# Two graph layers with nucleus attention, then masked edge attention

A Trainium2 kernel in raw Bass, and a series of changes to it. Each change is traced through the code, then its result is given.

`phase_h` normalizes `x`, writes its ReLU into `hb` with a column of ones, and builds split float16 queries and keys in `qs`, `kh2` and `kl2`. `layer_step` runs twice. For groups of three 128-row tiles TensorE forms logits, ScalarE exponentiates them, VectorE and ScalarE search a nucleus threshold in 19 bisection steps, and the cut rows are transposed and multiplied with `a_op`. Beside this, `sweep` multiplies 104 pieces of `adjT` from the rotating `slab` slots with `s_op` in the two `psS` banks; in the first step strip matmuls also put column sums into the same bank, and `swept` on ScalarE copies the results out. `phase_between`, `phase_mid` and `phase_edges` combine these sums and apply the final attention; inside each `nc.Block()` counted semaphores order the engines.

## The inputs

The reference program's inputs, by name, type and shape:

~~~text
x: float32 [3327, 256]
adj: float32 [3327, 3327]
L0_gnn_W1: float32 [256, 64]
L0_gnn_W2: float32 [64, 64]
L0_gnn_W3: float32 [256, 64]
L0_gnn_U1: float32 [2, 256, 256]
L0_gnn_U2: float32 [2, 256, 256]
L0_gnn_U3: float32 [2, 256, 256]
L0_gnn_gamma: float32 [256]
L0_gnn_beta: float32 [256]
L1_gnn_weight: float32 [256, 256]
L1_gnn_bias: float32 [256]
L1_gnn_node_w: float32 [256, 1]
L1_gnn_edge_w: float32 [256, 256]
~~~

## The kernel

This version passes the check below. Parts that the changes do not touch are left out, as marked.

~~~python
from contextlib import ExitStack
import numpy as np
import concourse.bass as bass
from concourse import mybir
ALU = mybir.AluOpType
ACT = mybir.ActivationFunctionType
F32 = mybir.dt.float32
F16 = mybir.dt.float16
BF16 = mybir.dt.bfloat16
AX = mybir.AxisListType
P = 128
N = 3327
NT = -(-N // P)
NPAD = NT * P
D = 256
DA = 64
KC = D // P
HALF = NT // 2
CH = 512
NCH = -(-N // CH)
NPAIR = NT // 2
GRP = 4
NGRP = -(-NT // GRP)
EPS = 1e-5
P_NUC = 0.9
NEG_BIG = -9000000000000000.0
BISECT = 19
LOG_STEP = 8.0
LEAST = 0.9 * (1 - P_NUC) / N
HROW = D + 1 + NT
TRIPLES = -(-NT // 3)
BEATS = 2 * BISECT + 2
MARGIN = 2.0 ** -19
PIECES = (0, 7, 14, 20, 26)
NPIECE = len(PIECES) - 1
class Own:
    def __init__(self, eng, sem):
        self.eng, self.sem, self.base, self.n = eng, sem, 0, 0
    def start(self, base):
        self.base, self.n = base, 0
    def link(self, ins):
        self.n += 1
        ins.then_inc(self.sem, 1)
        self.eng.wait_ge(self.sem, self.base + self.n)
def chunk_width(c):
    return min(CH, N - c * CH)
def group_blocks(q):
    return range(GRP * q, min(GRP * q + GRP, NT))
def program(nc, x, adjT, adjR, W1T, W2, W3, U1, U2, U3, gamma, beta, weight, bias, node_w, edge_w, ident_in, out):
    with ExitStack() as ctx:
        def scratch(name, shape):
            return nc.dram_tensor(name, shape, F32, kind="Internal").ap()
# ... lines 53 to 57 left out
        psum = [ctx.enter_context(nc.psum_tensor(f"bank{b}", [P, CH], F32)) for b in range(8)]
        def sb_in(stack):
            return lambda name, shape, dt: stack.enter_context(nc.sbuf_tensor(name, shape, dt))
        def sem(name):
            return ctx.enter_context(nc.semaphore(name))
# ... lines 63 to 70 left out
        def normalize(own, act_in, act_out, v, sq, mean, var, root, inv, tmp):
# ... lines 72 to 76 left out
            own.link(nc.vector.tensor_reduce(var[:], sq[:], AX.X, ALU.add))
            nc.vector.tensor_scalar(var[:], var[:], 1.0 / D, EPS, ALU.mult, ALU.add).then_inc(act_in, 1)
            own.eng.wait_ge(act_in, 2)
            own.eng.wait_ge(act_out, 2)
# ... lines 81 to 88 left out
            nc.scalar.activation(sq[:], v[:], ACT.Square).then_inc(act_out, 1)
            act.wait_ge(act_in, 2)
            nc.scalar.activation(root[:], var[:], ACT.Sqrt).then_inc(act_out, 1)
        with ExitStack() as l0:
            sb0 = sb_in(l0)
            qs = sb0("qs", [P, NPAD], F16)
            kh2 = sb0("kh2", [P, NPAD], F16)
            kl2 = sb0("kl2", [P, NPAD], F16)
            wq2 = sb0("wq2", [P, KC, P], F32)
            wk2 = sb0("wk2", [P, KC, P], F32)
            with ExitStack() as s0:
                sbs = sb_in(s0)
                hb = sbs("hb", [P, NT, HROW], F32)
                phase_h(nc, sem, psum, sb_in, locals())
                layer_step(nc, sem, psum, sb_in, 0, qs, kh2, kl2, adjT, ident, hb, hb,
                           sx_d[0], xa_d[0], rsum, csum, adjR)
            with ExitStack() as s1:
                sbs = sb_in(s1)
                x2 = sbs("x2", [P, NT, 2 * D], F32)
                xab = sbs("xab", [P, NT, D], F32)
                phase_between(nc, sem, psum, sb_in, locals())
                layer_step(nc, sem, psum, sb_in, 1, qs, kh2, kl2, adjT, ident, x2, xab,
                           sx_d[1], xa_d[1], rsum, csum)
        with ExitStack() as l1:
            sb1 = sb_in(l1)
            hth = sb1("hth", [P, KC, NPAD], F16)
            htl = sb1("htl", [P, KC, NPAD], F16)
            sup = sb1("sup", [P, NT, 2 * D], F16)
            natt = sb1("natt", [P, NT], F32)
            phase_mid(nc, sem, psum, sb_in, locals())
            phase_edges(nc, sem, psum, sb_in, locals())
def phase_h(nc, sem, psum, sb_in, env):
# ... lines 121 to 123 left out
    with ExitStack() as c:
# ... lines 125 to 140 left out
        def _(sp):
            sp.dma_start(xs[:], x).then_inc(loaded, 16)
            sp.dma_start(ident[:], ident_in).then_inc(loaded, 16)
            sp.dma_start(w1t[:], W1T).then_inc(loaded, 16)
            sp.dma_start(w2[:], W2).then_inc(loaded, 16)
            for half in range(2):
                sp.dma_start(wk2[:, :, half * DA:(half + 1) * DA],
                             W3.rearrange("(c p) n -> p c n", p=P)).then_inc(loaded, 16)
            with sp.Fori(0, NPAIR) as m:
                for u in range(2):
                    sp.wait_ge(h_ready, 2 * m + u + 1)
                    sp.dma_start(h_d[bass.ds(2 * m + u, 1)].rearrange("a p d -> p (a d)"), flat(hb[:, bass.ds(2 * m + u, 1), 0:D])).then_inc(h_stored, 16)
            sp.wait_ge(h_stored, 16 * NT)
        @block.vector
        def _(dve):
            own = Own(dve, own_dve)
            dve.wait_ge(loaded, 96)
            nc.vector.memset(hb[:, :, D:D + 1], 1.0).then_inc(consts, 1)
            nc.vector.memset(hb[:, :, D + 1:HROW], 0.0).then_inc(consts, 1)
            env["normalize"](own, var_ready, root_ready, xs, sq, mean, var, root, inv, tmp)
            base = own.n
            PER = 1
            with dve.Fori(0, NPAIR) as m:
                for u in range(2):
                    t = 2 * m + u
                    own.start(base + PER * t)
                    nc.vector.tensor_scalar(flat(hb[:, bass.ds(t, 1), 0:D]), flat(xs[:, bass.ds(t, 1), :]), 0.0, None,
                                            ALU.max).then_inc(h_ready, 1)
                    cols = bass.ds(t * P, P)
                    dve.wait_ge(k_high, t + 1)
                    nc.vector.tensor_tensor(kl2[:, cols], psum[2][:, 0:P], kh2[:, cols], ALU.subtract)
                    dve.wait_ge(q_high, t + 1)
                    own.link(nc.vector.tensor_tensor(qs[DA:P, cols], psum[3][DA:P, 0:P], q16[DA:P, 0, :], ALU.subtract))
                    nc.vector.tensor_copy(qs[0:DA, cols], q16[0:DA, 0, :]).then_inc(qk_taken, 1)
        @block.scalar
        def _(act):
            act.wait_ge(w12_done, 1)
            for half in range(2):
                nc.scalar.activation(wq2[:, :, half * DA:(half + 1) * DA],
                                     psum[0][:, 0:KC * DA].rearrange("p (c n) -> p c n", c=KC), ACT.Copy).then_inc(w12_ready, 1)
            env["square_and_root"](act, var_ready, root_ready, xs, sq, var, root)
            act.sem_inc(qk_taken, 1)
            with act.Fori(0, NPAIR) as m:
                for u in range(2):
                    t = 2 * m + u
                    act.wait_ge(xt_done, t + 1)
                    nc.scalar.activation(xT[:, u], psum[1][:, 0:D].rearrange("p (c n) -> p c n", c=KC), ACT.Copy).then_inc(xt_ready, 1)
                    act.wait_ge(qk_done, t + 1)
                    nc.scalar.activation(kh2[:, bass.ds(t * P, P)], psum[2][:, 0:P], ACT.Copy).then_inc(k_high, 1)
                    act.wait_ge(qk_taken, 1 + t)
                    nc.scalar.activation(q16[:, 0, :], psum[3][:, 0:P], ACT.Copy).then_inc(q_high, 1)
        @block.tensor
        def _(pe):
            pe.wait_ge(loaded, 96)
            for k in range(KC):
                last = nc.tensor.matmul(psum[0][:, k * DA:(k + 1) * DA], w1t[:, k * P:(k + 1) * P], w2[:], start=True, stop=True)
            last.then_inc(w12_done, 1)
            pe.wait_ge(w12_ready, 2)
            pe.sem_inc(xt_ready, 1)
            for m in range(NPAIR):
                for u in range(2):
                    t = 2 * m + u
                    pe.wait_ge(h_ready, t + 1)
                    pe.wait_ge(xt_ready, 1 + t)
                    for k in range(KC):
                        last = nc.tensor.transpose(psum[1][:, k * P:(k + 1) * P], hb[:, t, k * P:(k + 1) * P], ident[:])
                    last.then_inc(xt_done, 1)
                    pe.wait_ge(xt_ready, 1 + t + 1)
                    pe.wait_ge(qk_taken, 1 + t)
                    for w, bank in ((wk2, 2), (wq2, 3)):
                        for k in range(KC):
                            last = nc.tensor.matmul(psum[bank][:, 0:P], w[:, k, :], xT[:, u, k, :], start=(k == 0), stop=(k == KC - 1))
                    last.then_inc(qk_done, 1)
def due(b, start, stop, count):
    def before(x):
        return min(max(x - start, 0), stop - start) * count // (stop - start)
    return range(before(b), before(b + 1))
def roles(g):
    return [r for r in (0, 1, 2) if 3 * g + r < NT]
def load_order(g):
    return [r for r in (2, 0, 1) if r in roles(g)]
def home(g, r):
    return 3 * (g % 2) + (r + g // 2) % 3
def rate(it):
    if it + 1 < BISECT:
        up = 2.0 ** (LOG_STEP / 2 ** (it + 1))
        return up, 1.0 / up
    return 1.0 - MARGIN, 2.0 ** (-LOG_STEP / 2 ** it) * (1.0 - MARGIN)
def layer_step(nc, sem, psum, sb_in, s, qs, kh2, kl2, adjT, ident, s_op, a_op, sx_d, xa_d, rsum, csum, adjR=None):
    SW = D * (s + 1)
    SN = SW + (1 - s)
    SX = NT if s == 0 else 0
    tag = f"s{s}_"
    NSLAB = 2 if s else 4
    psL, psT, psA, psS = psum[0:2], psum[2:4], psum[4:6], psum[6:8]
    LOADS = [(g, r) for g in range(TRIPLES) for r in load_order(g)]
    DONE = [(g, r) for g in range(TRIPLES) for r in roles(g)]
    with ExitStack() as c:
        sb = sb_in(c)
        rows = sb(tag + "rows", [P, 6, NPAD], F32)
        dump = sb(tag + "dump", [P, N], BF16)
        adump = sb(tag + "adump", [P, N], BF16)
        slab = sb(tag + "slab", [P, NSLAB, 7, P], F32)
        wT = sb(tag + "wT", [P, 2, CH], F32)
        sx_out = sb(tag + "sx_out", [P, SW], F32)
        xa_out = sb(tag + "xa_out", [P, 2, D], F32)
        mx = sb(tag + "mx", [P, 6, NCH], F32)
        nb, Z, target, mid, hit, mass, kept, rk = (
            sb(tag + n, [P, 6], F32) for n in ("nb", "Z", "target", "mid", "hit", "mass", "kept", "rk"))
        cnt, gap, base, over, sgn, fac = (sb(tag + n, [P, 1], F32) for n in ("cnt", "gap", "base", "over", "sgn", "fac"))
        mean_rate = sb(tag + "mean_rate", [P, BISECT], F32)
        if s == 0:
            strip = sb("strip", [P, 2, 7 * P], F32)
            strip_in = [sem(f"strip_in{i}") for i in range(2)]
            parts = sb("parts", [P, NT, 1 + NT], F32)
        S = {n: sem(tag + n) for n in (
            "lg_done", "lg_free", "nb_ready", "exp_done", "w_ready", "rk_ready", "tr_done", "ev_done", "ax_done",
            "acc_free", "slab_used", "sa_free", "sx_stored", "col_done", "rows_zero", "rates", "a_eval", "a_begun", "a_base", "a_over", "a_sgn", "a_fac", "a_mid", "csum_done")}
        xa_stored = [sem(f"{tag}xa_stored{i}") for i in range(2)]
        slab_in = [sem(f"{tag}slab_in{i}") for i in range(NSLAB)]
        mass_done = [sem(f"{tag}mass{r}") for r in range(2)]
        begun, mid_ready, hit_ready = ([sem(f"{tag}{n}{r}") for r in range(2)] for n in ("begun", "mid", "hit"))
        def st(t, g, r):
            k = 3 * (g % 2) + r
            return t[:, k:k + 1]
        def row(g, r):
            return rows[:, home(g, r), 0:N]
        block = c.enter_context(nc.Block())
        @block.sync
        def _(sp):
            for i in range(NPIECE * NT):
                t, p = divmod(i, NPIECE)
                n = PIECES[p + 1] - PIECES[p]
                if i >= NSLAB:
                    sp.wait_ge(S["slab_used"], i - NSLAB + 1)
                sp.dma_start(slab[:, i % NSLAB, 0:n, :], adjT[t, :, PIECES[p]:PIECES[p + 1], :]).then_inc(slab_in[i % NSLAB], 16)
                if s == 0:
                    if i >= 2:
                        sp.wait_ge(S["slab_used"], i - 1)
                    sp.dma_start(strip[:, i % 2, 0:n * P], adjR[t, :, PIECES[p] * P:PIECES[p + 1] * P]).then_inc(strip_in[i % 2], 16)
        @block.gpsimd
        def _(pool):
            for it in range(BISECT):
                up, down = rate(it)
                nc.gpsimd.memset(mean_rate[:, it:it + 1], (up + down) / 2 * (1.0 if it + 1 < BISECT else -1.0)).then_inc(S["rates"], 1)
        @block.scalar
        def _(act):
            def exponent(l):
                g, r = LOADS[l]
                act.wait_ge(S["nb_ready"], l + 1)
                nc.scalar.activation(row(g, r), row(g, r), ACT.Exp, bias=st(nb, g, r),
                                     accum_out=st(Z, g, r)).then_inc(S["exp_done"], 1)
            def begin(g):
                act.wait_ge(S["exp_done"], LOADS.index((g, 2)) + 1)
                nc.scalar.activation(st(target, g, 2), st(Z, g, 2), ACT.Copy, scale=2.0 * P_NUC).then_inc(S["a_begun"], 1)
                nc.scalar.activation(st(mid, g, 2), st(Z, g, 2), ACT.Copy, scale=-LEAST * 2.0 ** LOG_STEP).then_inc(S["a_begun"], 1)
                act.wait_ge(S["a_begun"], 2 * (g + 1))
            def sides(g, n):
                nc.scalar.activation(base[:], st(mid, g, 2), ACT.Identity, scale=float(N), bias=st(target, g, 2)).then_inc(S["a_base"], 1)
            def settle(g, it):
                n = BISECT * g + it
# ... lines 302 to 311 left out
                act.wait_ge(S["a_fac"], n + 1)
                nc.scalar.activation(st(mid, g, 2), st(mid, g, 2), ACT.Copy, scale=fac[:]).then_inc(S["a_mid"], 1)
                act.wait_ge(S["a_mid"], n + 1)
            def evacuate(n):
                w = P * len(group_blocks(n % NGRP))
                act.wait_ge(S["tr_done"], n + 1)
                if n >= 2:
                    act.wait_ge(S["ax_done"], n - 1)
                nc.scalar.activation(wT[:, n % 2, 0:w], psT[n % 2][:, 0:w], ACT.Copy).then_inc(S["ev_done"], 1)
            def attended(f):
                act.wait_ge(S["ax_done"], NGRP * (f + 1))
                act.wait_ge(S["rk_ready"], f + 1)
                if f >= 2:
                    act.wait_ge(xa_stored[f % 2], 16 * (f // 2))
                nc.scalar.activation(xa_out[:, f % 2], psA[f % 2][:, 0:D], ACT.Copy, scale=rk[:, f % 6:f % 6 + 1]).then_inc(S["acc_free"], 1)
                act.wait_ge(S["acc_free"], f + 1)
                g, r = DONE[f]
                act.dma_start(xa_d[3 * g + r], xa_out[:, f % 2]).then_inc(xa_stored[f % 2], 16)
            def swept(t):
                act.wait_ge(S["slab_used"], NPIECE * (t + 1))
                if t >= 1:
                    act.wait_ge(S["sx_stored"], 16 * t)
                if s == 0:
                    nc.scalar.activation(parts[:, t, :], psS[t % 2][:, D:SN + NT], ACT.Copy).then_inc(S["col_done"], 1)
                nc.scalar.activation(sx_out[:], psS[t % 2][:, 0:SW], ACT.Copy).then_inc(S["sa_free"], 1)
                act.wait_ge(S["sa_free"], t + 1)
                act.dma_start(sx_d[t], sx_out[:]).then_inc(S["sx_stored"], 16)
            def fill(g, b):
                if g >= 1:
                    quads = NGRP * len(roles(g - 1))
                    for n in due(b, 1, 1 + quads, quads):
                        evacuate(3 * NGRP * (g - 1) + n)
                    for n in due(b, 3, 3 + quads, quads):
                        if n % NGRP == NGRP - 1:
                            attended(3 * (g - 1) + n // NGRP)
                    if b == 2:
                        swept(3 * (g - 1) + len(roles(g - 1)) - 1)
                for k in due(b, 12, 32, 2):
                    if g < TRIPLES and k < len(roles(g)) - 1:
# ... lines 351 to 356 left out
            for l in range(3):
                exponent(l)
            act.wait_ge(S["rates"], BISECT)
            for g in range(TRIPLES):
                if 2 in roles(g):
# ... lines 362 to 380 left out
        def _(dve):
# ... lines 382 to 391 left out
            def highest(l):
                g, r = LOADS[l]
                dve.wait_ge(S["lg_free"], NCH * (l + 1))
                nc.vector.tensor_reduce(st(nb, g, r), mx[:, home(g, r)], AX.X, ALU.max, negate=True).then_inc(S["nb_ready"], 1)
            def begin(g, r):
                dve.wait_ge(S["exp_done"], LOADS.index((g, r)) + 1)
                nc.vector.tensor_scalar(st(target, g, r), st(Z, g, r), P_NUC, None, ALU.mult).then_inc(begun[r], 1)
                nc.vector.tensor_scalar(st(mid, g, r), st(Z, g, r), LEAST * 2.0 ** LOG_STEP, None, ALU.mult).then_inc(begun[r], 1)
            def evaluate(g, it, r):
                n = BISECT * g + it
                if it == 0:
                    dve.wait_ge(begun[r], 2 * (g + 1))
                else:
                    dve.wait_ge(mid_ready[r], n)
                if n + r >= 1:
                    dve.wait_ge(mass_done[1 - r], n + r)
                nc.vector.scalar_tensor_tensor(out=dump[:], in0=row(g, r), scalar=st(mid, g, r), in1=row(g, r),
                                               op0=ALU.is_gt, op1=ALU.mult, accum_out=st(mass, g, r)).then_inc(mass_done[r], 1)
            def judge(g, it, r):
                n = BISECT * g + it
                up, down = rate(it)
                dve.wait_ge(mass_done[r], n + 1)
                nc.vector.tensor_scalar(st(hit, g, r), st(mass, g, r), st(target, g, r), up - down, ALU.is_ge, ALU.mult).then_inc(hit_ready[r], 1)
            def move(g, it, r):
                n = BISECT * g + it
                dve.wait_ge(hit_ready[r], n + 1)
                nc.vector.tensor_scalar(st(mid, g, r), st(hit, g, r), rate(it)[1], st(mid, g, r), ALU.add, ALU.mult).then_inc(mid_ready[r], 1)
            def cut(g, r):
                f = 3 * g + r
                if r == 2:
                    dve.wait_ge(S["a_mid"], BISECT * (g + 1))
                else:
                    dve.wait_ge(mid_ready[r], BISECT * (g + 1))
                nc.vector.scalar_tensor_tensor(out=row(g, r), in0=row(g, r), scalar=st(mid, g, r), in1=row(g, r),
                                               op0=ALU.is_gt, op1=ALU.mult,
                                               accum_out=kept[:, f % 6:f % 6 + 1]).then_inc(S["w_ready"], 1)
            def scale(f):
                dve.wait_ge(S["w_ready"], f + 1)
                if f >= 6:
                    dve.wait_ge(S["acc_free"], f - 5)
                nc.vector.reciprocal(rk[:, f % 6:f % 6 + 1], kept[:, f % 6:f % 6 + 1]).then_inc(S["rk_ready"], 1)
            nc.vector.memset(rows[:, :, N:NPAD], 0.0).then_inc(S["rows_zero"], 1)
            for n in range(3 * NCH):
                take(n)
                if n % NCH == NCH - 1:
                    highest(n // NCH)
            for g in range(TRIPLES):
                for r in range(2):
                    begin(g, r)
                for it in range(BISECT):
                    for r in range(2):
                        b = 2 * it + r
                        evaluate(g, it, r)
                        if it + r >= 1:
                            move(g, it + r - 1, 1 - r)
                        judge(g, it, r)
                        if g >= 1 and b == 2:
                            cut(g - 1, 2)
                        if g >= 1 and b == 3:
                            for q in roles(g - 1):
                                scale(3 * (g - 1) + q)
                        if g + 1 < TRIPLES:
                            loads = len(roles(g + 1))
                            start = 35 - 9 * loads
                            for n in due(b - 1, start, 35, NCH * loads):
                                if n % NCH == NCH - 1:
                                    highest(3 * (g + 1) + n // NCH)
                            for n in due(b, start, 35, NCH * loads):
                                take(3 * NCH * (g + 1) + n)
                cut(g, 0)
                move(g, BISECT - 1, 1)
                cut(g, 1)
            for q in roles(TRIPLES - 1):
                scale(3 * (TRIPLES - 1) + q)
            if s == 0:
                dve.wait_ge(S["col_done"], NT)
                nc.vector.tensor_reduce(csum[:], parts[:, :, 1:1 + NT].rearrange("p t j -> p j t"), AX.X, ALU.add).then_inc(S["csum_done"], 1)
                nc.vector.tensor_copy(rsum[:], parts[:, :, 0]).then_inc(S["csum_done"], 1)
                dve.wait_ge(S["csum_done"], 2)
        @block.tensor
        def _(pe):
            def logits(n):
                l, ch = divmod(n, NCH)
                g, r = LOADS[l]
                t = 3 * g + r
                w = chunk_width(ch)
                if n >= 2:
                    pe.wait_ge(S["lg_free"], n - 1)
                cols = slice(ch * CH, ch * CH + w)
                lhs = qs[:, t * P:(t + 1) * P]
                nc.tensor.matmul(psL[n % 2][:, 0:w], lhs, kh2[:, cols], start=True, stop=False)
                nc.tensor.matmul(psL[n % 2][:, 0:w], lhs, kl2[:, cols], start=False, stop=True).then_inc(S["lg_done"], 1)
            def sweep(i):
                t, p = divmod(i, NPIECE)
                acc = psS[t % 2][:, 0:SN]
                whole = psS[t % 2][:, 0:SN + SX]
                if p == 0:
                    if t >= 2:
                        pe.wait_ge(S["sa_free"], t - 1)
                    nc.tensor.matmul(whole, ident[:], s_op[:, t, 0:SN + SX], start=True, stop=False)
                pe.wait_ge(slab_in[i % NSLAB], 16 * (i // NSLAB + 1))
                for j in range(PIECES[p], PIECES[p + 1]):
                    ins = nc.tensor.matmul(acc, slab[:, i % NSLAB, j - PIECES[p], :], s_op[:, j, 0:SN], start=False, stop=(j == NT - 1))
                if s == 0:
                    pe.wait_ge(strip_in[i % 2], 16 * (i // 2 + 1))
                    for j in range(PIECES[p], PIECES[p + 1]):
                        k = j - PIECES[p]
                        ins = nc.tensor.matmul(psS[t % 2][:, SN + j:SN + j + 1], strip[:, i % 2, k * P:(k + 1) * P], s_op[:, 0, D:SN],
                                               start=False, stop=(j == NT - 1), skip_group_check=True)
                ins.then_inc(S["slab_used"], 1)
            def transposes(n):
                f, q = divmod(n, NGRP)
                g, r = DONE[f]
                if q == 0:
                    pe.wait_ge(S["w_ready"], f + 1)
                if n >= 2:
                    pe.wait_ge(S["ev_done"], n - 1)
                for k, j in enumerate(group_blocks(q)):
                    ins = nc.tensor.transpose(psT[n % 2][:, k * P:(k + 1) * P], rows[:, home(g, r), j * P:(j + 1) * P], ident[:])
                ins.then_inc(S["tr_done"], 1)
            def attend(n):
                f, q = divmod(n, NGRP)
                if q == 0 and f >= 2:
                    pe.wait_ge(S["acc_free"], f - 1)
                pe.wait_ge(S["ev_done"], n + 1)
                for k, j in enumerate(group_blocks(q)):
                    ins = nc.tensor.matmul(psA[f % 2][:, 0:D], wT[:, n % 2, k * P:(k + 1) * P], a_op[:, j, 0:D],
                                           start=(j == 0), stop=(j == NT - 1))
                ins.then_inc(S["ax_done"], 1)
            pe.wait_ge(S["rows_zero"], 1)
            for n in range(3 * NCH):
# ... lines 523 to 539 left out
def phase_between(nc, sem, psum, sb_in, env):
# ... lines 541 to 544 left out
    with ExitStack() as c:
# ... lines 546 to 559 left out
        def _(sp):
            sp.dma_start(u12[:, :, 0:D], U1[0].rearrange("(c p) n -> p c n", p=P)).then_inc(loaded, 16)
            sp.dma_start(u12[:, :, D:2 * D], U2[0].rearrange("(c p) n -> p c n", p=P)).then_inc(loaded, 16)
            sp.dma_start(u3[:], U3[0].rearrange("(c p) n -> p c n", p=P)).then_inc(loaded, 16)
            with sp.Fori(0, NPAIR) as m:
                for u in range(2):
                    t = 2 * m + u
                    sp.wait_ge(z_ready, 1 + 2 * m)
                    for n, dram in enumerate((sx_d[0], xa_d[0], h_d)):
                        sp.dma_start(tin[:, u, n, :], dram[bass.ds(t, 1)].rearrange("a p d -> p (a d)")).then_inc(t_in[u], 16)
        @block.vector
        def _(dve):
            own = Own(dve, own_dve)
            own.link(nc.vector.tensor_scalar(csum[:], csum[:], 1.0, None, ALU.add))
            own.link(nc.vector.tensor_scalar(csum[:], csum[:], 1e-12, None, ALU.max))
            own.link(nc.vector.reciprocal(cinv[:], csum[:]))
            own.link(nc.vector.tensor_scalar(rsum[:], rsum[:], 1e-12, None, ALU.max))
            own.link(nc.vector.reciprocal(rinv[:], rsum[:]))
            PER = 5
            with dve.Fori(0, NPAIR) as m:
                for u in range(2):
                    t = 2 * m + u
                    own.start(5 + PER * t)
                    t1 = bass.ds(t, 1)
                    cols = bass.ds(t * P, P)
                    dve.wait_ge(t_in[u], 48 * (m + 1))
                    own.link(nc.vector.tensor_scalar(flat(x2[:, t1, 0:D]), tin[:, u, 0], rinv[:, t1], None, ALU.mult))
                    own.link(nc.vector.tensor_scalar(flat(x2[:, t1, D:2 * D]), tin[:, u, 0], cinv[:, t1], None, ALU.mult))
                    own.link(nc.vector.tensor_copy(flat(xab[:, t1, :]), tin[:, u, 1]))
                    dve.wait_ge(k_high, t + 1)
                    nc.vector.tensor_tensor(kl2[:, cols], psum[2][:, 0:P], kh2[:, cols], ALU.subtract)
                    dve.wait_ge(q_high, t + 1)
                    nc.vector.tensor_tensor(qs[DA:P, cols], psum[3][DA:P, 0:P], q16[DA:P, :], ALU.subtract)
                    nc.vector.tensor_copy(qs[0:DA, cols], q16[0:DA, :])
                    dve.wait_ge(uz_done, t + 1)
                    dve.wait_ge(z_stored, 16 + 16 * t)
                    own.link(nc.vector.tensor_tensor(z[:, u], psum[5][:, 0:D], tin[:, u, 2], ALU.add))
                    own.link(nc.vector.scalar_tensor_tensor(out=z[:, u], in0=psum[4][:, 0:D], scalar=rinv[:, t1], in1=z[:, u],
                                                            op0=ALU.mult, op1=ALU.add))
                    nc.vector.scalar_tensor_tensor(out=z[:, u], in0=psum[4][:, D:2 * D], scalar=cinv[:, t1], in1=z[:, u],
                                                   op0=ALU.mult, op1=ALU.add).then_inc(z_ready, 1)
                    dve.wait_ge(z_ready, 1 + t + 1)
        @block.scalar
        def _(act):
            with act.Fori(0, NPAIR) as m:
                for u in range(2):
                    t = 2 * m + u
                    act.wait_ge(xt_done, t + 1)
                    nc.scalar.activation(xT[:, u], psum[1][:].rearrange("p (c n) -> p c n", n=P), ACT.Copy).then_inc(xt_ready, 1)
                    act.wait_ge(qk_done, t + 1)
                    nc.scalar.activation(kh2[:, bass.ds(t * P, P)], psum[2][:, 0:P], ACT.Copy).then_inc(k_high, 1)
                    act.wait_ge(z_ready, 1 + t)
                    nc.scalar.activation(q16[:], psum[3][:, 0:P], ACT.Copy).then_inc(q_high, 1)
                    act.wait_ge(z_ready, 1 + t + 1)
                    act.dma_start(z_d[bass.ds(t, 1)].rearrange("a p d -> p (a d)"), z[:, u]).then_inc(z_stored, 16)
            act.wait_ge(z_stored, 16 + 16 * NT)
        @block.tensor
        def _(pe):
            pe.wait_ge(loaded, 48)
            pe.sem_inc(xt_ready, 1)
            pe.sem_inc(z_ready, 1)
            pe.sem_inc(z_stored, 16)
            with pe.Fori(0, NPAIR) as m:
                for u in range(2):
                    t = 2 * m + u
                    pe.wait_ge(t_in[u], 48 * (m + 1))
                    pe.wait_ge(xt_ready, 1 + t)
                    for n in range(2):
                        for k in range(KC):
                            b = n * KC + k
                            last = nc.tensor.transpose(psum[1][:, b * P:(b + 1) * P], tin[:, u, n, k * P:(k + 1) * P], ident[:])
                    last.then_inc(xt_done, 1)
                    pe.wait_ge(xt_ready, 1 + t + 1)
                    pe.wait_ge(z_ready, 1 + t)
                    for w, bank in ((wk2, 2), (wq2, 3)):
                        for k in range(KC):
                            last = nc.tensor.matmul(psum[bank][:, 0:P], w[:, k, :], xT[:, u, KC + k, :], start=(k == 0), stop=(k == KC - 1))
                    last.then_inc(qk_done, 1)
                    for k in range(KC):
                        nc.tensor.matmul(psum[4][:], xT[:, u, k, :], u12[:, k, :], start=(k == 0), stop=(k == KC - 1))
                    for k in range(KC):
                        last = nc.tensor.matmul(psum[5][:, 0:D], xT[:, u, KC + k, :], u3[:, k, :], start=(k == 0), stop=(k == KC - 1))
                    last.then_inc(uz_done, 1)
def flat(ap):
    return ap.rearrange("p a d -> p (a d)")
def phase_mid(nc, sem, psum, sb_in, env):
    U1, U2, U3 = env["U1"], env["U2"], env["U3"]
    ident, z_d, x1_d = env["ident"], env["z_d"], env["x1_d"]
    sx_d, xa_d, rinv, cinv = (env[n] for n in ("sx_d", "xa_d", "rinv", "cinv"))
    hth, htl, sup, natt = (env[n] for n in ("hth", "htl", "sup", "natt"))
    with ExitStack() as c:
# ... lines 651 to 679 left out
        def _(sp):
            def w2d(ap):
                return ap.rearrange("(c p) n -> p c n", p=P)
            sp.dma_start(u12[:, :, 0:D], w2d(U1[1])).then_inc(loaded, 16)
            sp.dma_start(u12[:, :, D:2 * D], w2d(U2[1])).then_inc(loaded, 16)
            sp.dma_start(u3[:], w2d(U3[1])).then_inc(loaded, 16)
            sp.dma_start(wt[:], w2d(env["weight"])).then_inc(loaded, 16)
            sp.dma_start(ew[:], w2d(env["edge_w"])).then_inc(loaded, 16)
            sp.dma_start(nw[:, :, 0], env["node_w"]).then_inc(loaded, 16)
            sp.dma_start(gam[:], env["gamma"]).then_inc(loaded, 16)
            sp.dma_start(bet[:], env["beta"]).then_inc(loaded, 16)
            sp.dma_start(xx[:], env["x"]).then_inc(loaded, 16)
            with sp.Fori(0, NPAIR) as m:
                for u in range(2):
                    t = 2 * m + u
                    sp.wait_ge(y_ready, 1 + 2 * m)
                    sp.dma_start(tin[:, u, 0:2, :].rearrange("p a d -> p (a d)"), flat(sx_d[1][bass.ds(t, 1)].rearrange("a p d -> p a d"))).then_inc(t_in[u], 16)
                    for n, dram in ((2, xa_d[1]), (3, z_d)):
                        sp.dma_start(tin[:, u, n, :], flat(dram[bass.ds(t, 1)].rearrange("a p d -> p a d"))).then_inc(t_in[u], 16)
            sp.wait_ge(x1_ready, 1)
            sp.dma_start(x1_d, xx[:]).then_inc(x1_stored, 16)
            sp.wait_ge(x1_stored, 16)
        @block.vector
        def _(dve):
            own = Own(dve, own_dve)
            dve.wait_ge(loaded, 144)
            with dve.Fori(0, NPAIR) as m:
                for u in range(2):
# ... lines 708 to 716 left out
                    nc.vector.scalar_tensor_tensor(out=yt, in0=psum[4][:, D:2 * D], scalar=cinv[:, t1], in1=yt,
                                                   op0=ALU.mult, op1=ALU.add).then_inc(y_ready, 1)
            dve.wait_ge(y_ready, 1 + NT)
            own.start(2 * NT)
# ... lines 721 to 723 left out
            own.link(nc.vector.tensor_tensor(y[:], y[:], bet[:].unsqueeze(1).to_broadcast(wide), ALU.add))
            nc.vector.tensor_tensor(xx[:], xx[:], y[:], ALU.add).then_inc(x1_ready, 1)
            dve.wait_ge(x1_ready, 1)
            own.link(nc.vector.tensor_copy(y[:], xx[:]))
# ... lines 728 to 730 left out
            with dve.Fori(0, NT) as t:
                t1 = bass.ds(t, 1)
                cols = bass.ds(t * P, P)
                dve.wait_ge(ht_done, 1 + t)
                nc.vector.tensor_scalar(h2[:], flat(y[:, t1, :]), 0.0, None, ALU.max).then_inc(h2_ready, 1)
                dve.wait_ge(hi_ready, 2 * (t + 1))
                nc.vector.tensor_tensor(htl[:, :, cols], psum[2][:, 0:D].rearrange("p (c n) -> p c n", c=KC), hth[:, :, cols], ALU.subtract)
# ... lines 738 to 740 left out
            dve.wait_ge(na[0], 1)
            nc.vector.tensor_reduce(col[:, 0:1], natt[:], AX.X, ALU.max).then_inc(na[1], 1)
            dve.wait_ge(na[2], 1)
            nc.vector.tensor_scalar(col[:, 1:2], col[:, 1:2], -1.0, None, ALU.mult).then_inc(na[3], 1)
            dve.wait_ge(na[5], 1)
            own.link(nc.vector.reciprocal(col[:, 2:3], col[:, 3:4]))
            own.link(nc.vector.tensor_scalar(natt[:], natt[:], col[:, 2:3], None, ALU.mult))
        @block.gpsimd
        def _(pool):
            pool.wait_ge(pr_taken, 1 + NT)
            nc.gpsimd.affine_select(out=natt[:], in_=natt_in[:], pattern=[[-P, NT]], base=N - 1, channel_multiplier=-1,
                                    compare_op=ALU.is_ge, fill=-3e38).then_inc(na[0], 1)
            pool.wait_ge(na[1], 1)
            nc.gpsimd.partition_all_reduce(col[:, 1:2], col[:, 0:1], P, bass.bass_isa.ReduceOp.max).then_inc(na[2], 1)
            pool.wait_ge(na[4], 1)
            nc.gpsimd.partition_all_reduce(col[:, 3:4], col[:, 2:3], P, bass.bass_isa.ReduceOp.add).then_inc(na[5], 1)
        @block.scalar
        def _(act):
            with act.Fori(0, NT) as t:
                act.wait_ge(xt_done, t + 1)
                act.wait_ge(y_ready, 1 + t)
                nc.scalar.activation(xT[:, 0:4], psum[0][:].rearrange("p (c n) -> p c n", n=P), ACT.Copy)
                nc.scalar.activation(xT[:, 4:6], psum[1][:, 0:D].rearrange("p (c n) -> p c n", n=P), ACT.Copy).then_inc(xt_ready, 1)
            for n in range(2):
                env["square_and_root"](act, var_ready[n], root_ready[n], y, sq, var, root)
            with act.Fori(0, NT) as t:
                cols = bass.ds(t * P, P)
                act.wait_ge(ht_done, 1 + t + 1)
                nc.scalar.activation(hT[:], psum[1][:, 0:D].rearrange("p (c n) -> p c n", n=P), ACT.Copy).then_inc(ht_ready, 1)
                act.wait_ge(pr_done, t + 1)
                nc.scalar.activation(hth[:, :, cols], psum[2][:, 0:D].rearrange("p (c n) -> p c n", c=KC), ACT.Copy).then_inc(hi_ready, 1)
                nc.scalar.activation(flat(sup[:, bass.ds(t, 1), 0:D]), psum[3][:, 0:D], ACT.Copy).then_inc(hi_ready, 1)
            act.wait_ge(na[3], 1)
            nc.scalar.activation(natt[:], natt[:], ACT.Exp, bias=col[:, 1:2], accum_out=col[:, 2:3]).then_inc(na[4], 1)
# ... lines 775 to 814 left out
def phase_edges(nc, sem, psum, sb_in, env):
# ... lines 816 to 818 left out
    with ExitStack() as c:
# ... lines 820 to 831 left out
        S = {n: sem("e_" + n) for n in (
# ... lines 833 to 842 left out
        def _(sp):
            def load(t, u):
                sp.dma_start(adj[:, u], flat(adjR[bass.ds(t, 1)].rearrange("a p d -> p a d"))).then_inc(S[f"adj_in{u}"], 16)
            def load_x(t, u):
                sp.dma_start(xr[:, u], flat(x1_d[:, bass.ds(t, 1), :])).then_inc(S[f"xr_in{u}"], 16)
            def store(t, u):
                sp.dma_start(flat(out[:, bass.ds(t, 1), :]), o[:, u]).then_inc(S[f"out_stored{u}"], 16)
            sp.dma_start(bias[:], env["bias"]).then_inc(S["bias_in"], 16)
            for t in range(2):
                load(t, t)
                load_x(t, t)
            with sp.Fori(1, NT // 2) as m:
                for u in range(2):
                    t = 2 * m + u
                    sp.wait_ge(S["w_ready"], t - 1)
                    load(t, u)
                    sp.wait_ge(S["out_ready"], t + 1)
                    load_x(t, u)
                    store(t - 2, u)
            for t in range(NT - 2, NT):
                sp.wait_ge(S["out_ready"], 2 + t + 1)
                store(t, t % 2)
            for u in range(2):
                sp.wait_ge(S[f"out_stored{u}"], 16 + 16 * (NT // 2))
        @block.gpsimd
        def _(pool):
            with pool.Fori(0, NT // 2) as m:
                for u in range(2):
                    t = 2 * m + u
                    pool.wait_ge(S["adj_in%d" % u], 16 * (m + 1))
                    pool.wait_ge(S["exp_done"], t + 1)
                    nc.gpsimd.tensor_tensor(em[:, u], em[:, u], adj[:, u], ALU.mult).then_inc(S["w_ready"], 1)
        @block.scalar
        def _(act):
            def exps(t, par):
                act.wait_ge(S["nb_ready"], t + 1)
                act.wait_ge(S["out_ready"], t + 1)
                nc.scalar.activation(em[:, par, 0:N], em[:, par, 0:N], ACT.Exp, bias=nb[:, par:par + 1],
                                     accum_out=den[:, par:par + 1]).then_inc(S["exp_done"], 1)
            def body(t, m, par, last):
                if not last:
                    exps(t + 1, 1 - par)
                for q in range(NGRP):
                    g = NGRP * t + q
                    b = (NGRP * par + q) % 2
                    w = P * len(group_blocks(q))
                    act.wait_ge(S["tr_done"], g + 1)
                    act.wait_ge(S["ax_done"], g + 1)
                    nc.scalar.activation(wh[:, b, 0:w], psT[b][:, 0:w], ACT.Copy).then_inc(S["hi_done"], 1)
            act.wait_ge(S["zero"], 1)
            exps(0, 0)
            tiles(act, body)
        @block.vector
        def _(dve):
            own = Own(dve, S["own_dve"])
            nc.vector.memset(em[:, :, N:NPAD], 0.0).then_inc(S["zero"], 1)
            PER = 3
# ... lines 900 to 904 left out
            def take(t, par):
                for ch in range(NCH):
                    b = (NCH * par + ch) % 2
                    w = chunk_width(ch)
                    dve.wait_ge(S["lg_done"], NCH * t + ch + 1)
                    nc.vector.tensor_scalar(em[:, par, ch * CH:ch * CH + w], psL[b][:, 0:w], 1.0, None, ALU.mult, ALU.max,
                                            accum_out=mx[:, par, ch:ch + 1]).then_inc(S["lg_free"], 1)
                dve.wait_ge(S["lg_free"], 2 + NCH * (t + 1))
                nc.vector.tensor_reduce(nb[:, par:par + 1], mx[:, par], AX.X, ALU.max, negate=True).then_inc(S["nb_ready"], 1)
# ... lines 914 to 986 left out
_OUT = (P, NT, D)
def kernel(**inputs):
# ... lines 989 to 1010 left out
    args = {k: nc.dram_tensor(k + "_dram", v.shape, mybir.dt.from_np(v.dtype), kind="ExternalInput").ap() for k, v in arrays.items()}
    out = nc.dram_tensor("out_dram", _OUT, F32, kind="ExternalOutput").ap()
# ... lines 1013 to 1017 left out
~~~

## The check

Each version is built for the chip and then run in the instruction-level simulator with its race detector on. The run must end, and the outputs must be finite and agree with the reference within bounds. A version can fail by a data race (a PSUM bank conflict among them), a semaphore race, a deadlock, NaN or inf, wrong values, a read of memory that it has not written, or a refusal by the build. The simulator fills memory that was never written with NaN and refuses most reads of bytes that still belong to an earlier tile.

## Change 1, to the kernel above

~~~diff
--- before.py
+++ after.py
@@ -27,7 +27,7 @@
 BISECT = 19
 LOG_STEP = 8.0
 LEAST = 0.9 * (1 - P_NUC) / N
-HROW = D + 1 + NT
+HROW = D + 1
 TRIPLES = -(-NT // 3)
 BEATS = 2 * BISECT + 2
 MARGIN = 2.0 ** -19
@@ -155,8 +155,7 @@
         def _(dve):
             own = Own(dve, own_dve)
             dve.wait_ge(loaded, 96)
-            nc.vector.memset(hb[:, :, D:D + 1], 1.0).then_inc(consts, 1)
-            nc.vector.memset(hb[:, :, D + 1:HROW], 0.0).then_inc(consts, 1)
+            nc.vector.memset(hb[:, :, D:HROW], 1.0).then_inc(consts, 1)
             env["normalize"](own, var_ready, root_ready, xs, sq, mean, var, root, inv, tmp)
             base = own.n
             PER = 1
@@ -229,7 +228,6 @@
 def layer_step(nc, sem, psum, sb_in, s, qs, kh2, kl2, adjT, ident, s_op, a_op, sx_d, xa_d, rsum, csum, adjR=None):
     SW = D * (s + 1)
     SN = SW + (1 - s)
-    SX = NT if s == 0 else 0
     tag = f"s{s}_"
     NSLAB = 2 if s else 4
     psL, psT, psA, psS = psum[0:2], psum[2:4], psum[4:6], psum[6:8]
@@ -484,11 +482,10 @@
             def sweep(i):
                 t, p = divmod(i, NPIECE)
                 acc = psS[t % 2][:, 0:SN]
-                whole = psS[t % 2][:, 0:SN + SX]
                 if p == 0:
                     if t >= 2:
                         pe.wait_ge(S["sa_free"], t - 1)
-                    nc.tensor.matmul(whole, ident[:], s_op[:, t, 0:SN + SX], start=True, stop=False)
+                    nc.tensor.matmul(acc, ident[:], s_op[:, t, 0:SN], start=True, stop=False)
                 pe.wait_ge(slab_in[i % NSLAB], 16 * (i // NSLAB + 1))
                 for j in range(PIECES[p], PIECES[p + 1]):
                     ins = nc.tensor.matmul(acc, slab[:, i % NSLAB, j - PIECES[p], :], s_op[:, j, 0:SN], start=False, stop=(j == NT - 1))
@@ -497,7 +494,7 @@
                     for j in range(PIECES[p], PIECES[p + 1]):
                         k = j - PIECES[p]
                         ins = nc.tensor.matmul(psS[t % 2][:, SN + j:SN + j + 1], strip[:, i % 2, k * P:(k + 1) * P], s_op[:, 0, D:SN],
-                                               start=False, stop=(j == NT - 1), skip_group_check=True)
+                                               start=True, stop=True, skip_group_check=True)
                 ins.then_inc(S["slab_used"], 1)
             def transposes(n):
                 f, q = divmod(n, NGRP)
~~~

The change drops the zero columns of `hb`, seeds only `acc` with the identity matmul, and issues each strip matmul into its own column of `psS` with `start=True, stop=True`. Two things are to be checked: whether the sums in `acc` keep accumulating from piece to piece beside the strip matmuls in the same bank, and whether every wait on `consts` is met by one increment.

`sweep` opens tile `t` with the `start=True` identity matmul on `acc`, columns 0 to 256 of `psS[t % 2]`, and adds 26 blocks with `start=False` in pieces of 7, 7, 6 and 6. After each piece, that piece's strip matmuls write columns `SN + j` of the same 2 KiB bank on all 128 partitions, now with `start=True`. The Trainium skill's PSUM page states that such a matmul clears the written-bits of the whole bank in every quadrant it writes, and leaves the data.

After strips 0 to 6 the bits of `acc` are clear, so block 7, a `start=False` matmul, overwrites `acc` instead of adding. Blocks 14 and 20 do the same. `swept` therefore copies a sum of blocks 20 to 25 only. The identity term and 20 of 26 blocks are lost from `sx_d[0]` and, through column 256, from `rsum`, with no error raised.

The engine functions of `phase_h` are printed whole and name `consts` only on the merged memset, so a count of 1 starves no wait there.

Verdict: it gives wrong values.

Result: the version gave wrong values.

~~~text
output 0 (3327, 256): relative error 5.824e-01 (under 2e-2 is asked for); farthest at (2292, 199): 43.040618896484375 for 2.2981069087982178
~~~

## Change 2, to the kernel above

~~~diff
--- before.py
+++ after.py
@@ -484,11 +484,10 @@
             def sweep(i):
                 t, p = divmod(i, NPIECE)
                 acc = psS[t % 2][:, 0:SN]
-                whole = psS[t % 2][:, 0:SN + SX]
                 if p == 0:
                     if t >= 2:
                         pe.wait_ge(S["sa_free"], t - 1)
-                    nc.tensor.matmul(whole, ident[:], s_op[:, t, 0:SN + SX], start=True, stop=False)
+                    nc.tensor.matmul(acc, ident[:], s_op[:, t, 0:SN], start=True, stop=False)
                 pe.wait_ge(slab_in[i % NSLAB], 16 * (i // NSLAB + 1))
                 for j in range(PIECES[p], PIECES[p + 1]):
                     ins = nc.tensor.matmul(acc, slab[:, i % NSLAB, j - PIECES[p], :], s_op[:, j, 0:SN], start=False, stop=(j == NT - 1))
~~~

The change narrows the identity matmul that opens each tile in `sweep` from `whole` to `acc`, so the strip columns of `psS` no longer receive zeros from it. Two things are to be checked: whether each `start=False` strip matmul finds the written-bits of its column clear, and whether every strip column is written for tile `t` before `swept` copies it to `parts`.

The identity matmul keeps `start=True` and is the first matmul of tile `t` in its bank. It writes 128 partitions, so by the Trainium skill's PSUM page it clears the written-bits of the whole 2 KiB bank in all four quadrants, then sets those of the columns it writes, now 0 to 256. Columns 257 to 282 stay clear. `PIECES` cuts 26 blocks into 0–6, 7–13, 14–19 and 20–25, so each `SN + j` is addressed once per tile. That `start=False` matmul meets a clear bit and overwrites what tile `t - 2` left, while the matmuls onto `acc` meet set bits and add. For `s == 1`, `SX` is 0 and `whole` equalled `acc`.

`ins` after the strip loop is the piece's last strip matmul, and it raises `slab_used`. Matmuls complete in program order, and `swept` waits for `NPIECE * (t + 1)`, four pieces per tile. All 26 strip columns are then written, and the copy of `D:SN + NT`, columns 256 to 282, reads only columns this tile wrote.

Verdict: it passes the check.

Result: the version passed the check.

## Change 3, on top of change 2

~~~diff
--- before.py
+++ after.py
@@ -27,7 +27,7 @@
 BISECT = 19
 LOG_STEP = 8.0
 LEAST = 0.9 * (1 - P_NUC) / N
-HROW = D + 1 + NT
+HROW = D + 1
 TRIPLES = -(-NT // 3)
 BEATS = 2 * BISECT + 2
 MARGIN = 2.0 ** -19
@@ -155,8 +155,7 @@
         def _(dve):
             own = Own(dve, own_dve)
             dve.wait_ge(loaded, 96)
-            nc.vector.memset(hb[:, :, D:D + 1], 1.0).then_inc(consts, 1)
-            nc.vector.memset(hb[:, :, D + 1:HROW], 0.0).then_inc(consts, 1)
+            nc.vector.memset(hb[:, :, D:HROW], 1.0).then_inc(consts, 1)
             env["normalize"](own, var_ready, root_ready, xs, sq, mean, var, root, inv, tmp)
             base = own.n
             PER = 1
@@ -229,7 +228,6 @@
 def layer_step(nc, sem, psum, sb_in, s, qs, kh2, kl2, adjT, ident, s_op, a_op, sx_d, xa_d, rsum, csum, adjR=None):
     SW = D * (s + 1)
     SN = SW + (1 - s)
-    SX = NT if s == 0 else 0
     tag = f"s{s}_"
     NSLAB = 2 if s else 4
     psL, psT, psA, psS = psum[0:2], psum[2:4], psum[4:6], psum[6:8]
~~~

The change removes the zero columns from `hb` by shrinking `HROW` to `D + 1`, merges the two memsets into one of ones, and deletes `SX`. Two things are to be checked: whether no remaining access uses `SX` or a column of `hb` beyond `D`, and whether every wait on `consts` is satisfied by the single increment that remains.

In the version it starts from, `sweep` reads `s_op[:, t, 0:SN]`, `s_op[:, j, 0:SN]` and `s_op[:, 0, D:SN]`. For `s == 0`, `SN` is 257, so the highest column read is 256, which is `HROW - 1`. `attend` reads `a_op[:, j, 0:D]`; `phase_h` writes and stores `0:D` and transposes `k * P:(k + 1) * P` for `k` below 2. The memset of `D:HROW` covers exactly column 256, one element per tile, and fills the ones that the row sums and strip matmuls use. The PSUM slices use `SN + j` and `SN + NT`, not `SX`, and `whole` is already gone, so `sweep` has no use of the deleted name. No zeros are missed: the identity matmul's `start=True` clears the bank's written-bits, so each strip matmul overwrites its column.

The merged memset raises `consts` once where two memsets raised it twice. The four engine functions of `phase_h` are printed whole, and `consts` stands in them only as the target of that `then_inc`. No wait there asks for a count of 2.

Verdict: it passes the check.

Result: the version passed the check.

## Change 4, on top of change 3

~~~diff
--- before.py
+++ after.py
@@ -101,7 +101,7 @@
                 hb = sbs("hb", [P, NT, HROW], F32)
                 phase_h(nc, sem, psum, sb_in, locals())
                 layer_step(nc, sem, psum, sb_in, 0, qs, kh2, kl2, adjT, ident, hb, hb,
-                           sx_d[0], xa_d[0], rsum, csum, adjR)
+                           sx_d[0], xa_d[0], rsum, csum)
             with ExitStack() as s1:
                 sbs = sb_in(s1)
                 x2 = sbs("x2", [P, NT, 2 * D], F32)
@@ -225,7 +225,7 @@
         up = 2.0 ** (LOG_STEP / 2 ** (it + 1))
         return up, 1.0 / up
     return 1.0 - MARGIN, 2.0 ** (-LOG_STEP / 2 ** it) * (1.0 - MARGIN)
-def layer_step(nc, sem, psum, sb_in, s, qs, kh2, kl2, adjT, ident, s_op, a_op, sx_d, xa_d, rsum, csum, adjR=None):
+def layer_step(nc, sem, psum, sb_in, s, qs, kh2, kl2, adjT, ident, s_op, a_op, sx_d, xa_d, rsum, csum):
     SW = D * (s + 1)
     SN = SW + (1 - s)
     tag = f"s{s}_"
@@ -248,9 +248,7 @@
         cnt, gap, base, over, sgn, fac = (sb(tag + n, [P, 1], F32) for n in ("cnt", "gap", "base", "over", "sgn", "fac"))
         mean_rate = sb(tag + "mean_rate", [P, BISECT], F32)
         if s == 0:
-            strip = sb("strip", [P, 2, 7 * P], F32)
-            strip_in = [sem(f"strip_in{i}") for i in range(2)]
-            parts = sb("parts", [P, NT, 1 + NT], F32)
+            colacc = sb("colacc", [P, NT, P], F32)
         S = {n: sem(tag + n) for n in (
             "lg_done", "lg_free", "nb_ready", "exp_done", "w_ready", "rk_ready", "tr_done", "ev_done", "ax_done",
             "acc_free", "slab_used", "sa_free", "sx_stored", "col_done", "rows_zero", "rates", "a_eval", "a_begun", "a_base", "a_over", "a_sgn", "a_fac", "a_mid", "csum_done")}
@@ -271,16 +269,25 @@
                 n = PIECES[p + 1] - PIECES[p]
                 if i >= NSLAB:
                     sp.wait_ge(S["slab_used"], i - NSLAB + 1)
+                    if s == 0:
+                        sp.wait_ge(S["col_done"], i - NSLAB + 2)
                 sp.dma_start(slab[:, i % NSLAB, 0:n, :], adjT[t, :, PIECES[p]:PIECES[p + 1], :]).then_inc(slab_in[i % NSLAB], 16)
-                if s == 0:
-                    if i >= 2:
-                        sp.wait_ge(S["slab_used"], i - 1)
-                    sp.dma_start(strip[:, i % 2, 0:n * P], adjR[t, :, PIECES[p] * P:PIECES[p + 1] * P]).then_inc(strip_in[i % 2], 16)
         @block.gpsimd
         def _(pool):
+            def column_sums(i):
+                p = i % NPIECE
+                part = colacc[:, PIECES[p]:PIECES[p + 1], :]
+                pool.wait_ge(slab_in[i % NSLAB], 16 * (i // NSLAB + 1))
+                pool.wait_ge(S["col_done"], max(i - NPIECE, 0) + 1 + (i >= NPIECE))
+                nc.gpsimd.tensor_tensor(part, part, slab[:, i % NSLAB, 0:PIECES[p + 1] - PIECES[p], :], ALU.add).then_inc(S["col_done"], 1)
+            if s == 0:
+                nc.gpsimd.memset(colacc[:], 0.0).then_inc(S["col_done"], 1)
             for it in range(BISECT):
                 up, down = rate(it)
                 nc.gpsimd.memset(mean_rate[:, it:it + 1], (up + down) / 2 * (1.0 if it + 1 < BISECT else -1.0)).then_inc(S["rates"], 1)
+            if s == 0:
+                for i in range(NPIECE * NT):
+                    column_sums(i)
         @block.scalar
         def _(act):
             def exponent(l):
@@ -330,7 +337,7 @@
                 if t >= 1:
                     act.wait_ge(S["sx_stored"], 16 * t)
                 if s == 0:
-                    nc.scalar.activation(parts[:, t, :], psS[t % 2][:, D:SN + NT], ACT.Copy).then_inc(S["col_done"], 1)
+                    nc.scalar.activation(rsum[:, t:t + 1], psS[t % 2][:, D:D + 1], ACT.Copy)
                 nc.scalar.activation(sx_out[:], psS[t % 2][:, 0:SW], ACT.Copy).then_inc(S["sa_free"], 1)
                 act.wait_ge(S["sa_free"], t + 1)
                 act.dma_start(sx_d[t], sx_out[:]).then_inc(S["sx_stored"], 16)
@@ -462,10 +469,9 @@
             for q in roles(TRIPLES - 1):
                 scale(3 * (TRIPLES - 1) + q)
             if s == 0:
-                dve.wait_ge(S["col_done"], NT)
-                nc.vector.tensor_reduce(csum[:], parts[:, :, 1:1 + NT].rearrange("p t j -> p j t"), AX.X, ALU.add).then_inc(S["csum_done"], 1)
-                nc.vector.tensor_copy(rsum[:], parts[:, :, 0]).then_inc(S["csum_done"], 1)
-                dve.wait_ge(S["csum_done"], 2)
+                dve.wait_ge(S["col_done"], 1 + NPIECE * NT)
+                nc.vector.tensor_reduce(csum[:], colacc[:], AX.X, ALU.add).then_inc(S["csum_done"], 1)
+                dve.wait_ge(S["csum_done"], 1)
         @block.tensor
         def _(pe):
             def logits(n):
@@ -489,12 +495,6 @@
                 pe.wait_ge(slab_in[i % NSLAB], 16 * (i // NSLAB + 1))
                 for j in range(PIECES[p], PIECES[p + 1]):
                     ins = nc.tensor.matmul(acc, slab[:, i % NSLAB, j - PIECES[p], :], s_op[:, j, 0:SN], start=False, stop=(j == NT - 1))
-                if s == 0:
-                    pe.wait_ge(strip_in[i % 2], 16 * (i // 2 + 1))
-                    for j in range(PIECES[p], PIECES[p + 1]):
-                        k = j - PIECES[p]
-                        ins = nc.tensor.matmul(psS[t % 2][:, SN + j:SN + j + 1], strip[:, i % 2, k * P:(k + 1) * P], s_op[:, 0, D:SN],
-                                               start=False, stop=(j == NT - 1), skip_group_check=True)
                 ins.then_inc(S["slab_used"], 1)
             def transposes(n):
                 f, q = divmod(n, NGRP)
~~~

The change replaces the strip matmuls with GPSIMD `column_sums`, which adds each `slab` piece into `colacc` for `csum`, and has ScalarE write `rsum` directly from `psS`. Two things are to be checked: whether the `col_done` counts order every reuse of a `slab` slot and of a `colacc` part, and whether `rsum` and `csum` are complete and hold the right sums when `phase_between` reads them.

The `colacc` memset and each `column_sums` raise `col_done` by one, so sum i − 4 brings it to i − 2. SP refills a slot at `slab_used` i − 3 and `col_done` i − 2, when TensorE and GPSIMD have both finished piece i − 4. `column_sums(i)` waits for 1, the memset, when i is below 4, and otherwise for i − 2, the previous sum into the same part. GPSIMD waits only on `slab_in` and its own counts, and SP waits on GPSIMD only for piece i − 4, so no circle forms.

A slab's partition indexes a node of block `j`, its last axis the rows of tile `t`; adding over 26 tiles and reducing that axis gives column sums. VectorE waits for 1 + 4 · 26 = 105, the memset plus 104 sums. `swept` waits for all four pieces, then copies column 256 to `rsum`. The next activation raises `sa_free`, which ScalarE awaits; its queue is strict FIFO. The replaced wait for `NT` counted 26 `swept` calls, so every column is written. `layer_step` closes its `nc.Block()` before `phase_between`, the same kind of boundary that already hands `kl2` from `phase_h` to `logits`.

Verdict: it passes the check.

Result: the version passed the check.
